# A change to a kernel

A Trainium2 kernel in raw Bass. Each change is traced through the code before it is run; then its result is given, and at the end why.

## The inputs

From the reference program:

~~~python
kernel_name = 'mk_xattn_ffn_d1_seqx_r8_b68cb5'
~~~

The reference program's inputs, by name, type and shape:

~~~text
x: float32 [8, 256, 128]
ctx_1024: float32 [8, 256, 128]
L0_xattn_W_Q: float32 [128, 128]
L0_xattn_W_K: float32 [128, 128]
L0_xattn_W_V: float32 [128, 128]
L0_xattn_W_O: float32 [128, 128]
L0_ffn_Wr: float32 [128, 8]
L0_ffn_br: float32 [8]
L0_ffn_W1: float32 [8, 128, 256]
L0_ffn_b1: float32 [8, 256]
L0_ffn_W2: float32 [8, 256, 128]
L0_ffn_b2: float32 [8, 128]
~~~

## The kernel

This version passes the check below. Parts that the changes do not touch are left out, as marked.

~~~python
from contextlib import ExitStack
import concourse.bass as bass
from concourse import mybir
F32 = mybir.dt.float32
F32R = mybir.dt.float32r
BF16 = mybir.dt.bfloat16
U32 = mybir.dt.uint32
I32 = mybir.dt.int32
ALU = mybir.AluOpType
ACT = mybir.ActivationFunctionType
AX = mybir.AxisListType
# ... lines 12 to 18 stand in the diff
def build(nc, x, ctx_t, w_attn, wr, br, w_experts, out):
    B, S, D = x.shape
    H, DH = 8, D // 8
    E = br.shape[0]
    HID = 2 * D
    TT = S // P
    NT = B * TT
    HC = HID // P
    PAIRS = H // 2
    UNITS = TT * TT
    HQ = H * P
    BANK = 512
# ... lines 31 to 35 left out
    group_of = {b: g for g, members in enumerate(GROUPS) for b in members}
    region = [len(members) * S for members in GROUPS]
    tiles = [2 * len(members) * TT + E - 1 for members in GROUPS]
    first_tile = [sum(tiles[:g]) for g in range(len(GROUPS))]
    MAXT = -(-max(tiles) // 4) * 4
    BUFS, Y_BUFS, H_BUFS = 6, 6, 3
    with ExitStack() as stack:
        def sb(name, shape, dt=F32):
            return stack.enter_context(nc.sbuf_tensor(name, shape, dt))
        def ps(name, shape, dt=F32):
            return stack.enter_context(nc.psum_tensor(name, shape, dt))
        def sem(name):
            return stack.enter_context(nc.semaphore(name))
        ident = sb("ident", [P, P])
        neg_ident = sb("neg_ident", [P, P], F32R)
# ... lines 51 to 57 stand in the diff
        e_row = [sb(f"e_row{g}", [P, E]) for g in range(len(GROUPS))]
        neg_half = sb("neg_half", [P, 2 * B])
# ... lines 60 to 63 left out
        x_all = sb("x_all", [P, NT, D])
        ctxT = sb("ctxT", [P, B, S])
        ln1_stats = sb("ln1_stats", [P, NT, 6])
        ln1_mv = sb("ln1_mv", [P, NT, 2])
        ln1_var = sb("ln1_var", [P, NT])
        ln1_rstd = sb("ln1_rstd", [P, NT])
        ln1_neg = sb("ln1_neg", [P, NT])
        ln1_off = sb("ln1_off", [P, NT])
        minus_one = sb("minus_one", [P, NT])
# ... lines 73 to 78 left out
        v_pad = sb("v_pad", [P, 3, TT, H, 32])
# ... lines 80 to 105 left out
        chosen = sb("chosen", [P, NT, E], BF16)
# ... lines 107 to 109 left out
        pos = sb("pos", [P, 2, NT], U32)
        xg = [nc.dram_tensor(f"xg{g}", (E * region[g], ROW), F32, kind="Internal").ap() for g in range(len(GROUPS))]
        ytok = nc.dram_tensor("ytok", (2 * B * S, D), F32, kind="Internal").ap()
        count = sb("count", [P, E])
        past_k = sb("past_k", [P, E, E])
# ... lines 115 to 135 stand in the diff
        xgT = sb("xgT", [P, 3, P])
        hT = sb("hT", [P, H_BUFS, HC, P])
        y = sb("y", [P, Y_BUFS, D])
        ids = sb("ids", [P, Y_BUFS], U32)
        gap_exp = sb("gap_exp", [P, NT])
        gap_exp1 = sb("gap_exp1", [P, NT])
        gate1 = sb("gate1", [P, NT])
        gate2 = sb("gate2", [P, NT])
# ... lines 144 to 147 left out
        kv_ps = ps("kv_ps", [P, BANK])
        post_ps = ps("post_ps", [P, BANK])
        h_ps = ps("h_ps", [P, BANK])
        xy_ps = ps("xy_ps", [P, BANK])
        wq_in, small_in, x0_in, x1_in, x_in, ctx_in, ctx_rest_in = (
            sem("wq_in"), sem("small_in"), sem("x0_in"), sem("x1_in"), sem("x_in"), [sem("ctx0_in"), sem("ctx1_in")], sem("ctx_rest_in"))
        ident_zeroed, ident_made, pool_made, neg_ident_made = (
# ... lines 155 to 157 left out
        v_zeroed, q_zeroed = sem("v_zeroed"), [sem("q_zeroed0"), sem("q_zeroed1")]
        ln1_step, ln1_var_made, ln1_rstd_made, xn_made = (
# ... lines 160 to 164 left out
        k_stack_in, q_stack_in = [sem("k_stack_in0"), sem("k_stack_in1")], [sem("q_stack_in0"), sem("q_stack_in1")]
        v_done, v_taken = sem("v_done"), sem("v_taken")
        scores_done, max_made, shifted, exp_made = (
            sem("scores_done"), sem("max_made"), sem("shifted"), sem("exp_made"))
        sum_step = sem("sum_step")
        sum_made = [sem(f"sum_made{u}") for u in range(UNITS)]
        log_made, rcp_made, attn_made = sem("log_made"), sem("rcp_made"), sem("attn_made")
        av_done, heads_taken, wo_done, x1_made = (
            sem("av_done"), sem("heads_taken"), sem("wo_done"), sem("x1_made"))
        ln2_step, ln2_var_made, ln2_neg_made, ln2_rstd_made, x1n_made, xrow_made = (
            sem("ln2_step"), sem("ln2_var_made"), sem("ln2_neg_made"), sem("ln2_rstd_made"), sem("x1n_made"), sem("xrow_made"))
        ln1_off_step, ln1_off_made, ln2_off_made = (
            sem("ln1_off_step"), sem("ln1_off_made"), sem("ln2_off_made"))
        k_low_done, q_low_done = sem("k_low_done"), sem("q_low_done")
        x1T_done, x1T_taken, logits_done, logits_made = (
# ... lines 180 to 187 stand in the diff
        xg_done, xgT_taken, h_done, relu_made, y_done, ids_made, y_made = (
            sem("xg_done"), sem("xgT_taken"), sem("h_done"), sem("relu_made"), sem("y_done"), sem("ids_made"), sem("y_made"))
        y_sent = [sem(f"y_sent{k}") for k in range(Y_BUFS)]
        gap_exp_made, gate_step, gates_made = sem("gap_exp_made"), sem("gate_step"), sem("gates_made")
        y_in_here = [sem(f"y_in_here{k}") for k in range(4)]
        y1_added, out_made, stored = sem("y1_added"), sem("out_made"), [sem(f"stored{k}") for k in range(4)]
        def wait(eng, semaphore, n):
            if n > 0:
                eng.wait_ge(semaphore, n)
        def group_end(b):
            return b == GROUPS[group_of[b]][-1]
        def group_at(n):
            g = max(g for g in range(len(GROUPS)) if n >= first_tile[g])
            return g, n - first_tile[g]
# ... lines 202 to 218 stand in the diff
            return h_ps[:, 0:P] if b < EARLY else e_rcp[:, u, :]
        def hidden(n):
# ... lines 221 to 223 left out
        def xgT_ps(n):
            if roomy(n):
                return score_ps[:, 1, n % 2 * BANK:n % 2 * BANK + P]
            return kv_ps[:, 0:P]
# ... lines 228 to 230 left out
            return xy_ps[:, 0:P]
        SLOTS = UNITS * B
# ... lines 233 to 238 stand in the diff
            def spill_k(b):
                sp.wait_ge(k_hi_made, b + 1)
                sp.wait_ge(k_lo_made, b + 1)
                for part, spilled in enumerate((k_spilled, k_spilled2)):
                    src = k_parts[:, part, :].bitcast(F32).unsqueeze(1).to_broadcast([P, 2, S])
# ... lines 244 to 248 left out
            def load_k_stack(b):
                sp.wait_ge(k_spilled, 16 * (b + 1))
                sp.wait_ge(k_spilled2, 16 * (b + 1))
                wait(sp, scores_done, UNITS * (b - 1))
# ... lines 253 to 277 left out
            def load_tile(n):
                g, at = group_at(n)
                if at == 0:
                    sp.wait_ge(where_made, g + 1)
                    known[g, 0] = places(g, 0)
                    sp.wait_ge(sent[g], 16 * 2 * TT * len(GROUPS[g]))
                wait(sp, y_made, n - BUFS + 1)
                rows, weights = known[g, at // 4]
                sp.dma_start(xt[:, n % BUFS, :], xg[g][bass.ds(rows[at % 4], P), :]).then_inc(xt_in[n % BUFS], 16)
                sp.dma_start(wb[:, n % BUFS, :], w_experts[bass.ds(weights[at % 4], P), :]).then_inc(wb_in[n % BUFS], 16)
                if at % 4 == 3 and at + 1 < tiles[g]:
                    known[g, at // 4 + 1] = places(g, at + 1)
# ... lines 290 to 305 left out
            def turn(n):
# ... lines 307 to 309 left out
                if b + 2 < B:
                    if u == 1:
                        spill_k(b + 2)
                    if u == 2:
                        load_k_stack(b + 2)
# ... lines 315 to 325 stand in the diff
            spill_k(0)
            spill_q(0)
# ... lines 328 to 334 left out
            for g in range(len(GROUPS)):
# ... lines 336 to 353 left out
        def _(pe):
# ... lines 355 to 370 left out
            def transpose_xn(b):
# ... lines 372 to 374 left out
                for t in range(TT):
                    mm = nc.tensor.transpose(kv_ps[:, t * P:(t + 1) * P], xn[:, b % 3, t, :], ident[:])
# ... lines 377 to 380 left out
            def project_v(b):
# ... lines 382 to 384 left out
                for t in range(TT):
                    mm = nc.tensor.matmul(kv_ps[:, t * P:(t + 1) * P], ctxT[:, b, t * P:(t + 1) * P],
                                          w_qkvo[:, 2, :], start=True, stop=True)
                mm.then_inc(v_done, 1)
            def scores(b, u):
# ... lines 390 to 394 left out
                for j in range(PAIRS):
                    mm = nc.tensor.matmul(
# ... lines 397 to 400 left out
            def subtract_max(b, u):
                pe.wait_ge(max_made, UNITS * b + u + 1)
                m4 = shift_m[:, u % 2, :].unsqueeze(1).to_broadcast([P, BANK // P, P])
                for half in range(2):
                    mm = nc.tensor.matmul(score_ps[:, u % 2, half * BANK:(half + 1) * BANK], neg_ident[:], m4,
                                          start=False, stop=True, skip_group_check=True)
                mm.then_inc(shifted, 1)
            def head_sum(b, u):
# ... lines 409 to 412 left out
                for h in range(H):
                    mm = nc.tensor.matmul(xy_ps[:, 0:P], ident[:], e_sb[:, u, h * P:(h + 1) * P],
                                          start=(h == 0), stop=(h == H - 1))
                mm.then_inc(sum_made[u], 1)
            def attend_values(b):
# ... lines 418 to 422 left out
                for odd in range(2):
                    for kt in range(TT):
                        for g in range(PAIRS):
                            h = 2 * g + odd
                            mm = nc.tensor.matmul(post_ps[32 * g:32 * g + 32, 0:S], v_pad[:, b % 3, kt, h, :],
                                                  attn[:, b % 2, kt, h, :], start=(odd == 0 and kt == 0),
                                                  stop=(odd == 1 and kt == TT - 1))
                mm.then_inc(av_done, 1)
            def project_out(b):
                pe.wait_ge(heads_taken, b + 1)
                for t in range(TT):
                    mm = nc.tensor.matmul(post_ps[:, t * P:(t + 1) * P], headsT[:, t * P:(t + 1) * P],
                                          w_qkvo[:, 3, :], start=True, stop=True)
                mm.then_inc(wo_done, 1)
            def transpose_x1(b):
                pe.wait_ge(x1_made, b + 1)
                pe.wait_ge(x1n_made, b + 1)
                for t in range(TT):
# ... lines 441 to 446 stand in the diff
                                          start=True, stop=True)
# ... lines 448 to 453 stand in the diff
                                 start=True, stop=False, skip_group_check=True)
                for t in range(head, at):
                    nc.tensor.matmul(post_ps[:, 32:32 + TT * E], ones[:], chosen[:, t:t + 1, :].to_broadcast([P, TT, E]),
                                     start=False, stop=False, skip_group_check=True)
                nc.tensor.matmul(post_ps[:, 32 + E:32 + 2 * E], ones[:], chosen[:, at, :], start=False, stop=True,
                                 skip_group_check=True).then_inc(rank_done, 1)
                if group_end(b):
                    pe.wait_ge(slot_made, b + 1)
                    for t in range(head, at + TT):
                        mm = nc.tensor.matmul(post_ps[:, 64:64 + E], ones[:], chosen[:, t, :], start=(t == head),
                                              stop=(t == at + TT - 1), skip_group_check=True)
                    mm.then_inc(rank_done, 1)
            def transpose_tile(n):
                pe.wait_ge(xt_in[n % BUFS], 16 * (n // BUFS + 1))
                if roomy(n):
                    pe.wait_ge(exp_made, UNITS * B)
# ... lines 470 to 476 stand in the diff
                pe.wait_ge(wb_in[n % BUFS], 16 * (n // BUFS + 1))
                pe.wait_ge(xgT_taken, n + 1)
                pe.wait_ge(attn_made, UNITS * EARLY)
                wait(pe, relu_made, n - 1 if roomy(n) and roomy(n - 1) else n)
                for c in range(HC):
                    mm = nc.tensor.matmul(hidden(n)[:, c * P:(c + 1) * P], wb[:, n % BUFS, c * P:(c + 1) * P],
                                          xgT[:, n % 3, :], start=True, stop=True)
                mm.then_inc(h_done, 1)
            def expert_down(n):
                pe.wait_ge(relu_made, n + 1)
                wait(pe, y_made, n - 1 if roomy(n) and roomy(n - 1) else n)
                pe.wait_ge(log_made, UNITS * EARLY)
                for c in range(HC):
# ... lines 490 to 509 stand in the diff
                elif u == 2:
                    if 0 <= old < B:
                        rank(old)
                elif u == 3:
# ... lines 514 to 517 left out
                if u == 0:
                    if 0 <= old < B:
# ... lines 520 to 525 left out
                elif u == 2:
# ... lines 527 to 530 left out
                else:
                    if 0 <= done < B:
# ... lines 533 to 548 stand in the diff
            transpose_xn(0)
            project_q(0)
# ... lines 551 to 553 left out
            scores(0, 0)
            scores(0, 1)
# ... lines 556 to 567 stand in the diff
                act.wait_ge(done, b + 1)
                nc.scalar.activation(dst, src, ACT.Copy).then_inc(made, 1)
# ... lines 570 to 576 stand in the diff
                op.then_inc(xn_made, 1)
# ... lines 578 to 582 left out
            def take_k_lo(b):
                act.wait_ge(k_low_done, b - 1)
                nc.scalar.activation(k_parts[:, 1, :], kv_ps[:, 0:S], ACT.Copy).then_inc(k_lo_made, 1)
            def take_q_lo(b):
                act.wait_ge(q_low_done, b - 1)
                nc.scalar.activation(q_parts[:, 1, :], kv_ps[:, 0:S], ACT.Copy).then_inc(q_lo_made, 1)
            def take_k_hi(b):
                wait(act, k_spilled, 16 * b)
# ... lines 591 to 617 left out
            def take_heads(b):
                wait(act, wo_done, b)
                take(headsT[:], post_ps[:, 0:S], av_done, b, heads_taken)
            def take_x1T(b):
                wait(act, logits_done, b)
                take(x1T[:], post_ps[:, 0:S], x1T_done, b, x1T_taken)
            def take_xgT(n):
                wait(act, h_done, n - 2)
                take(xgT[:, n % 3, :], xgT_ps(n), xg_done, n, xgT_taken)
            def relu(n):
                act.wait_ge(h_done, n + 1)
                wait(act, y_done, n - H_BUFS + 1)
                for c in range(HC):
# ... lines 631 to 646 stand in the diff
                nc.scalar.activation(gap_exp[:, at], gap[:, at], ACT.Exp).then_inc(gap_exp_made, 1)
            def turn(n):
                b, u = divmod(n, UNITS)
                old, done, coming = b - 2, b - 1, b + 2
                if u == 0:
                    if 0 <= old < B:
                        make_x1n(old)
                elif u == 1:
                    if coming < B:
                        take_k_lo(coming)
                elif u == 3:
# ... lines 658 to 663 left out
                if u == 0 and 0 <= old < B:
# ... lines 665 to 672 stand in the diff
                    if b + 3 < B:
                        make_xn(b + 3)
                elif u == 1:
                    if coming < B:
                        take_xnT(coming)
                elif u == 2:
                    if coming < B:
                        take_q_hi(coming)
# ... lines 681 to 688 stand in the diff
            act.dma_start(x_all[:, TT:2 * TT, :], x_rows[:, TT:2 * TT, :]).then_inc(x1_in, 16)
            act.dma_start(ctxT[:, 1, :], ctx_t[1]).then_inc(ctx_in[1], 16)
            act.dma_start(x_all[:, 2 * TT:NT, :], x_rows[:, 2 * TT:NT, :]).then_inc(x_in, 16)
            act.dma_start(wr_sb[:], wr).then_inc(small_in, 16)
            act.dma_start(br_sb[:], br.unsqueeze(0).to_broadcast([P, E])).then_inc(small_in, 16)
# ... lines 694 to 702 left out
            for n in range(UNITS * PERIODS + 1):
# ... lines 704 to 711 stand in the diff
                for t in range(lo, hi):
                    op = nc.vector.bn_stats(ln1_stats[:, t, :], x_all[:, t, :])
                op.then_inc(ln1_step, 1)
                dve.wait_ge(ln1_step, 2 * at + 1)
                for t in range(lo, hi):
                    op = nc.vector.bn_aggr(ln1_mv[:, t, :], ln1_stats[:, t, :])
                op.then_inc(ln1_step, 1)
                dve.wait_ge(ln1_step, 2 * at + 2)
                nc.vector.tensor_scalar(ln1_var[:, lo:hi], ln1_mv[:, lo:hi, 1], EPS, None, ALU.add).then_inc(ln1_var_made, 1)
            def ln1_end(b, at):
                dve.wait_ge(ln1_rstd_made, at + 1)
# ... lines 723 to 757 left out
            def head_sum(b, u):
# ... lines 759 to 761 left out
                nc.vector.tensor_reduce(e_sum[:, u, :], e_sb[:, u, :].rearrange("p (h q) -> p q h", h=H),
                                        AX.X, ALU.add).then_inc(sum_made[u], 1)
            def normalize(b, u):
                kt, qt = u // TT, u % TT
                dve.wait_ge(rcp_made, UNITS * b + u + 1)
                if u == 0:
                    wait(dve, av_done, b - 1)
                nc.vector.tensor_tensor(attn[:, b % 2, kt, :, qt * P:(qt + 1) * P],
                                        e_sb[:, u, :].rearrange("p (h q) -> p h q", h=H),
                                        rcp_at(b, u).unsqueeze(1).to_broadcast([P, H, P]),
# ... lines 772 to 777 stand in the diff
                dve.wait_ge(logits_made, b + 1)
# ... lines 779 to 785 left out
                nc.vector.tensor_tensor(gap[:, TT * b:TT * b + TT], top8[:, :, 1], top8[:, :, 0],
                                        ALU.subtract).then_inc(gap_made, 1)
# ... lines 788 to 790 left out
                for c in range(2):
                    nc.vector.tensor_tensor(onehot[:, c], iota8[:].unsqueeze(1).to_broadcast([P, TT, E]),
                                            top2_at[:, c, :].unsqueeze(2).to_broadcast([P, TT, E]),
                                            ALU.is_equal).then_inc(router_step, 1)
                dve.wait_ge(router_step, at + 5)
                nc.vector.tensor_tensor(chosen[:, TT * b:TT * b + TT, :], onehot[:, 0], onehot[:, 1],
                                        ALU.add).then_inc(chosen_made, 1)
            def take_rank(b):
                g = group_of[b]
                dve.wait_ge(rank_done, b + 1 + sum(1 for c in range(b) if group_end(c)))
                nc.vector.tensor_tensor(slot[:], post_ps[:, 32:32 + TT * E].rearrange("p (t e) -> p t e", e=E),
                                        e_row[g][:].unsqueeze(1).to_broadcast([P, TT, E]), ALU.add).then_inc(slot_made, 1)
            def place_rows(b):
                dve.wait_ge(slot_made, b + 1)
                for c in range(2):
                    nc.vector.tensor_tensor(slot_of[:, c], onehot[:, c], slot[:], ALU.mult).then_inc(slot_step, 1)
                dve.wait_ge(slot_step, 3 * b + 2)
# ... lines 808 to 860 stand in the diff
                    dve.wait_ge(skip_made, g + 1)
                wait(dve, y_sent[n % Y_BUFS], 16 * (n // Y_BUFS))
                dve.wait_ge(xt_in[n % BUFS], 16 * (n // BUFS + 1))
                nc.vector.tensor_tensor(ids[:, n % Y_BUFS:n % Y_BUFS + 1], xt[:, n % BUFS, D:D + 1].bitcast(U32), skip[g][:, at:at + 1],
# ... lines 865 to 870 stand in the diff
                nc.vector.tensor_scalar(gap_exp1[:, at], gap_exp[:, at], 1.0, None, ALU.add).then_inc(gate_step, 1)
# ... lines 872 to 874 left out
                nc.vector.tensor_tensor(gate2[:, at], gate1[:, at], gap_exp[:, at], ALU.mult).then_inc(gates_made, 1)
            def combine(b):
                g = group_of[b]
                dve.wait_ge(y_in_here[b % 4], 32 * (b // 4 + 1))
                dve.wait_ge(gates_made, g + 1)
                wait(dve, stored[b % 4], 16 * (b // 4))
# ... lines 881 to 887 left out
                for t in range(TT):
                    at = TT * b + t
                    op = nc.vector.scalar_tensor_tensor(out=y_out[:, b % 4, t, :], in0=y_in[:, b % 4, 1, t, :],
                                                        scalar=gate2[:, at:at + 1], in1=with_y1[:, b % 2, t, :],
                                                        op0=ALU.mult, op1=ALU.add)
                op.then_inc(out_made, 1)
            def turn(n):
                b, u = divmod(n, UNITS)
# ... lines 896 to 905 stand in the diff
                    choose_experts(old)
                if u == 2 and 0 <= old < B:
# ... lines 908 to 926 stand in the diff
            dve.wait_ge(x1_in, 16)
# ... lines 928 to 938 stand in the diff
            for n in range(tiles[0], tiles[0] + 8):
                give_y(n)
            make_gates(0)
            make_gates(1)
            for k, n in enumerate(range(tiles[0] + 8, sum(tiles))):
                if k % 2 == 0 and k // 2 < len(GROUPS[0]):
                    combine(GROUPS[0][k // 2])
                give_y(n)
            for b in GROUPS[1]:
                combine(b)
        @block.gpsimd
        def _(pool):
            def ln1_rstd_of(lo, hi, at):
# ... lines 952 to 957 stand in the diff
                at = 2 * pool_sums(UNITS * b + u)
                pool.wait_ge(exp_made, UNITS * b + u + 1)
                e = e_sb[:, u, :]
                nc.gpsimd.tensor_tensor(half_sum[:], e[:, 0:HQ // 2], e[:, HQ // 2:HQ], ALU.add).then_inc(sum_step, 1)
                pool.wait_ge(sum_step, at + 1)
                nc.gpsimd.tensor_tensor(quarter_sum[:], half_sum[:, 0:HQ // 4], half_sum[:, HQ // 4:HQ // 2],
                                        ALU.add).then_inc(sum_step, 1)
                pool.wait_ge(sum_step, at + 2)
                nc.gpsimd.tensor_tensor(e_sum[:, u, :], quarter_sum[:, 0:P], quarter_sum[:, P:2 * P],
                                        ALU.add).then_inc(sum_made[u], 1)
            def ln2_end(b):
                pool.wait_ge(ln2_var_made, b + 1)
                wait(pool, x1n_made, b)
# ... lines 971 to 987 left out
            def send_y(n):
                pool.wait_ge(ids_made, n + 1)
                pool.wait_ge(y_made, n + 1)
# ... lines 991 to 996 stand in the diff
                    ln2_end(b - 2)
                if u == 3 and 0 <= b - 2 < B:
                    send_rows(b - 2, 0)
                if u == 0 and 0 <= b - 3 < B:
# ... lines 1001 to 1010 stand in the diff
            pool.wait_ge(ident_zeroed, 1)
            nc.gpsimd.affine_select(out=ident[:], in_=ident[:], compare_op=ALU.not_equal, fill=1.0, base=0,
                                    pattern=[[-1, P]], channel_multiplier=1).then_inc(ident_made, 1)
            pool.wait_ge(neg_half_made, 2)
            ln1_rstd_of(0, TT, 0)
            ln1_rstd_of(TT, 2 * TT, 1)
# ... lines 1017 to 1021 left out
            nc.gpsimd.affine_select(out=before[:], in_=ones[:], compare_op=ALU.is_gt, fill=0.0, base=0,
                                    pattern=[[1, P]], channel_multiplier=-1).then_inc(const_step, 1)
            nc.gpsimd.affine_select(out=tri[:], in_=tri[:], compare_op=ALU.is_ge, fill=0.0, base=0,
# ... lines 1025 to 1049 stand in the diff
            for n in range(UNITS * PERIODS + 1):
                turn(n)
            for n in range(tiles[0], sum(tiles)):
                send_y(n)
def kernel(x, ctx_1024, L0_xattn_W_Q, L0_xattn_W_K, L0_xattn_W_V, L0_xattn_W_O, L0_ffn_Wr, L0_ffn_br,
# ... lines 1055 to 1058 left out
    E, HID = L0_ffn_b1.shape
# ... lines 1060 to 1084 left out
~~~

## The check

Each version is built for the chip and then run in the instruction-level simulator with its race detector on. The run must end, and the outputs must be finite and agree with the reference within bounds. A version can fail by a data race, a semaphore race, a deadlock, NaN or inf, wrong values, a read of memory that it has not written, or a refusal by the build. The simulator fills memory that was never written with NaN and refuses most reads of bytes that still belong to an earlier tile.

## Change 1, to the kernel above

~~~diff
--- before.py
+++ after.py
@@ -12,7 +12,7 @@
 P = 128
 EPS = 1e-5
 GROUPS = ((0, 1, 2, 3), (4, 5, 6, 7))
-FFN_BEATS = {25: 1, 26: 1, 27: 2, 28: 2, 29: 2, 30: 2, 31: 2, 32: 2, 33: 2, 34: 1, 35: 1, 36: 1, 37: 1, 38: 2, 39: 1}
+FFN_STEPS = {26: 2, 27: 2, 28: 2, 29: 2, 30: 2, 31: 2, 32: 2, 33: 2, 34: 1, 35: 1, 36: 2, 37: 2, 38: 2, 39: 1}
 EARLY = 6
 HEAD_SUMS = (("pool", "pe", "pool", "pe"),) * EARLY + (("pool", "dve", "pool", "dve"),) * 2
 NOWHERE = 1 << 16
@@ -51,7 +51,6 @@
         before = sb("before", [P, P], BF16)
         ones = sb("ones", [P, P], BF16)
         iota8 = sb("iota8", [P, E])
-        iota_tile = sb("iota_tile", [P, MAXT])
         row_no = sb("row_no", [P, 1])
         tri = sb("tri", [P, E, E])
         at_k = sb("at_k", [P, E])
@@ -115,21 +114,19 @@
         n_tiles = sb("n_tiles", [P, E])
         below = sb("below", [P, E, E])
         upto = sb("upto", [P, E])
-        passed = sb("passed", [P, MAXT, E])
-        passed_tiles = sb("passed_tiles", [P, MAXT, E])
-        is_e = sb("is_e", [P, MAXT, E])
-        n_is_e = sb("n_is_e", [P, MAXT, E])
-        e_of = sb("e_of", [P, MAXT])
-        done_before = sb("done_before", [P, MAXT])
-        n_of = sb("n_of", [P, MAXT])
-        k128 = sb("k128", [P, MAXT])
-        start_raw = sb("start_raw", [P, MAXT])
-        e_base = sb("e_base", [P, MAXT])
-        where_f = sb("where_f", [P, 2, MAXT])
-        neg_dup = sb("neg_dup", [P, MAXT])
+        passed = sb("passed", [P, E])
+        passed_tiles = sb("passed_tiles", [P, E])
+        n_is_e = sb("n_is_e", [P, E])
+        e_of = sb("e_of", [P, 1])
+        done_before = sb("done_before", [P, 1])
+        n_of = sb("n_of", [P, 1])
+        k128 = sb("k128", [P, 1])
+        start_raw = sb("start_raw", [P, 1])
+        e_base = sb("e_base", [P, 1])
+        neg_dup = sb("neg_dup", [P, 1])
+        where_f = sb("where_f", [P, 3])
+        where = [sb(f"where{g}", [P, 2, MAXT], I32) for g in range(len(GROUPS))]
         is_dup = sb("is_dup", [P, MAXT])
-        skip_f = sb("skip_f", [P, MAXT])
-        where = [sb(f"where{g}", [P, 2, MAXT], I32) for g in range(len(GROUPS))]
         skip = [sb(f"skip{g}", [P, MAXT], U32) for g in range(len(GROUPS))]
         xt = sb("xt", [P, BUFS, ROW])
         wb = sb("wb", [P, BUFS, WCOLS])
@@ -180,8 +177,9 @@
             sem("x1T_done"), sem("x1T_taken"), sem("logits_done"), sem("logits_made"))
         router_step, chosen_made, rank_done, slot_made, slot_step, pos_made = (
             sem("router_step"), sem("chosen_made"), sem("rank_done"), sem("slot_made"), sem("slot_step"), sem("pos_made"))
-        gap_made, count_made, table_step, where_made, skip_made = (
-            sem("gap_made"), sem("count_made"), sem("table_step"), sem("where_made"), sem("skip_made"))
+        gap_made, count_made, table_step, where_done, where_made = (
+            sem("gap_made"), sem("count_made"), sem("table_step"), sem("where_done"), sem("where_made"))
+        table_made, dup_step, skip_made = sem("table_made"), sem("dup_step"), sem("skip_made")
         filled = [sem(f"filled{g}") for g in range(len(GROUPS))]
         sent = [sem(f"sent{g}") for g in range(len(GROUPS))]
         xt_in, wb_in = [sem(f"xt_in{k}") for k in range(BUFS)], [sem(f"wb_in{k}") for k in range(BUFS)]
@@ -202,17 +200,22 @@
         def last_of_group(n):
             g, at = group_at(n)
             return first_tile[g] + tiles[g] - 1
-        def beats_in(i):
-            start = sum(FFN_BEATS.get(j, 0) for j in range(i))
-            return range(start, start + FFN_BEATS.get(i, 0))
-        FREE = sum(FFN_BEATS.values())
-        assert FREE == tiles[0]
+        def steps_before(i):
+            return sum(FFN_STEPS.get(j, 0) for j in range(i))
+        def steps_in(i):
+            return range(steps_before(i), steps_before(i + 1))
+        FREE = tiles[0]
+        assert steps_before(UNITS * (B + 2)) == tiles[0] + 2
+        def tile_at(step, lag):
+            g = 0 if step < tiles[0] + 2 else 1
+            at = step - lag - (tiles[0] + 2) * g
+            return first_tile[g] + at if 0 <= at < tiles[g] else None
         def roomy(n):
             return n >= FREE
-        def mid_beat(i):
-            return beats_in(i)[0:1]
-        def late_beats(i):
-            return beats_in(i)[1:]
+        def mid_step(i):
+            return steps_in(i)[0:1]
+        def late_steps(i):
+            return steps_in(i)[1:]
         def sum_by(b, u):
             return HEAD_SUMS[b][u]
         def rcp_at(b, u):
@@ -233,6 +236,10 @@
         PERIODS = B + 2
         def pool_sums(n):
             return sum(1 for k in range(n) if sum_by(k // UNITS, k % UNITS) == "pool")
+        def table_ps(g):
+            return kv_ps if g == 0 else post_ps
+        TABLE_TURNS = (UNITS * (GROUPS[0][-1] + 3), UNITS * (GROUPS[1][-1] + 2) + 3)
+        FIRST_LOADS = min(FFN_STEPS) - 1
         block = stack.enter_context(nc.Block())
         @block.sync
         def _(sp):
@@ -315,11 +322,12 @@
                     if u == 3:
                         spill_q(b + 2)
                         load_q_stack(b + 2)
-                ready = beats_in(n)
-                if ready:
-                    first = ready.start + BUFS if ready.start else 0
-                    for m in range(min(first, tiles[0]), min(ready.stop + BUFS, tiles[0])):
-                        load_tile(m)
+                for m in range(loads_before(n), loads_before(n + 1)):
+                    load_tile(m)
+            def loads_before(i):
+                if i <= FIRST_LOADS:
+                    return 0
+                return min(tiles[0], max(BUFS, steps_before(i) + 4))
             x_rows = x.rearrange("b (t p) d -> p (b t) d", p=P)
             sp.dma_start(x_all[:, 0:TT, :], x_rows[:, 0:TT, :]).then_inc(x0_in, 16)
             sp.dma_start(ctxT[:, 0, :], ctx_t[0]).then_inc(ctx_in[0], 16)
@@ -441,6 +449,8 @@
                     mm = nc.tensor.transpose(post_ps[:, t * P:(t + 1) * P], xrow[:, TT * b + t, 0, 0:D], ident[:])
                 mm.then_inc(x1T_done, 1)
             def route(b):
+                if b == 0:
+                    pe.wait_ge(small_in, 32)
                 pe.wait_ge(x1T_taken, b + 1)
                 for t in range(TT):
                     mm = nc.tensor.matmul(post_ps[:, t * E:(t + 1) * E], x1T[:, t * P:(t + 1) * P], wr_sb[:],
@@ -448,6 +458,8 @@
                 mm.then_inc(logits_done, 1)
             def rank(b):
                 g = group_of[b]
+                if b == 0:
+                    pe.wait_ge(pool_made, 1)
                 pe.wait_ge(chosen_made, b + 1)
                 at, head = TT * b, TT * GROUPS[g][0]
                 nc.tensor.matmul(post_ps[:, 32:32 + TT * E], before[:], chosen[:, at:at + TT, :].rearrange("p t e -> p (t e)"),
@@ -470,7 +482,7 @@
                     pe.wait_ge(log_made, UNITS * B)
                     wait(pe, xgT_taken, n - 1)
                 else:
-                    pe.wait_ge(v_taken, B)
+                    pe.wait_ge(skip_made, 1)
                     wait(pe, xgT_taken, n)
                 nc.tensor.transpose(xgT_ps(n), xt[:, n % BUFS, 0:D], ident[:]).then_inc(xg_done, 1)
             def expert_up(n):
@@ -490,20 +502,28 @@
                     mm = nc.tensor.matmul(y_ps(n), hT[:, n % H_BUFS, c, :], wb[:, n % BUFS, W2_AT + c * D:W2_AT + (c + 1) * D],
                                           start=(c == 0), stop=(c == HC - 1))
                 mm.then_inc(y_done, 1)
-            def beat(n):
-                last = last_of_group(n)
-                if group_at(n)[1] == 0:
-                    transpose_tile(n)
-                    transpose_tile(n + 1)
-                    expert_up(n)
-                if n + 2 <= last:
-                    transpose_tile(n + 2)
-                if n + 1 <= last:
-                    expert_up(n + 1)
-                expert_down(n)
+            def place_table(g):
+                pe.wait_ge(table_made, g + 1)
+                if g == 0:
+                    pe.wait_ge(v_taken, B)
+                for c in range(3):
+                    mm = nc.tensor.matmul(table_ps(g)[:, c * MAXT:(c + 1) * MAXT], where_f[:, c:c + 1].to_broadcast([P, P]),
+                                          ident[:, 0:MAXT], start=True, stop=True)
+                mm.then_inc(where_done, 1)
+            def step(k):
+                if tile_at(k, 0) is not None:
+                    transpose_tile(tile_at(k, 0))
+                if tile_at(k, 1) is not None:
+                    expert_up(tile_at(k, 1))
+                if tile_at(k, 2) is not None:
+                    expert_down(tile_at(k, 2))
             def turn(n):
                 b, u = divmod(n, UNITS)
                 old, done, coming = b - 2, b - 1, b + 2
+                if n == TABLE_TURNS[0]:
+                    place_table(0)
+                elif n == TABLE_TURNS[1]:
+                    place_table(1)
                 if u == 1:
                     if coming < B:
                         low_k(coming)
@@ -533,16 +553,16 @@
                         project_out(done)
                     if coming < B:
                         project_v(coming)
-                for m in mid_beat(n):
-                    beat(m)
+                for k in mid_step(n):
+                    step(k)
                 if n + 2 < SLOTS:
                     scores((n + 2) // UNITS, (n + 2) % UNITS)
                 if u == 0 and 0 <= old < B:
                     route(old)
                 if n < SLOTS:
                     head_sum(b, u)
-                for m in late_beats(n):
-                    beat(m)
+                for k in late_steps(n):
+                    step(k)
             pe.wait_ge(ident_made, 1)
             pe.wait_ge(wq_in, 16)
             project_k(0)
@@ -556,12 +576,10 @@
             project_v(0)
             project_v(1)
             pe.wait_ge(neg_ident_made, 1)
-            pe.wait_ge(small_in, 32)
-            pe.wait_ge(pool_made, 1)
             for n in range(UNITS * PERIODS + 1):
                 turn(n)
-            for n in range(tiles[0], sum(tiles)):
-                beat(n)
+            for k in range(tiles[0] + 2, sum(tiles) + 4):
+                step(k)
         @block.scalar
         def _(act):
             def take(dst, src, done, b, made):
@@ -570,7 +588,7 @@
             def normalise(dst, src, off, rstd, t):
                 return nc.scalar.activation(dst, src, ACT.Identity, bias=off[:, t:t + 1], scale=rstd[:, t:t + 1])
             def make_xn(b):
-                act.wait_ge(ln1_off_made, 1)
+                act.wait_ge(ln1_off_made, 1 if b == 2 else 2)
                 wait(act, xnT_done, b - 2)
                 for t in range(TT * b, TT * b + TT):
                     op = normalise(xn[:, b % 3, t - TT * b, :], x_all[:, t, :], ln1_off, ln1_rstd, t)
@@ -631,16 +649,11 @@
                     op = nc.scalar.activation(hT[:, n % H_BUFS, c, :], hidden(n)[:, c * P:(c + 1) * P], ACT.Relu,
                                               bias=wb[:, n % BUFS, B1_AT + c:B1_AT + c + 1])
                 op.then_inc(relu_made, 1)
-            def beat(n):
-                last = last_of_group(n)
-                if group_at(n)[1] == 0:
-                    take_xgT(n)
-                    take_xgT(n + 1)
-                    relu(n)
-                if n + 2 <= last:
-                    take_xgT(n + 2)
-                if n + 1 <= last:
-                    relu(n + 1)
+            def step(k):
+                if tile_at(k, 0) is not None:
+                    take_xgT(tile_at(k, 0))
+                if tile_at(k, 1) is not None:
+                    relu(tile_at(k, 1))
             def gates_exp(g):
                 act.wait_ge(gap_made, GROUPS[g][-1] + 1)
                 at = slice(TT * GROUPS[g][0], TT * GROUPS[g][-1] + TT)
@@ -665,8 +678,8 @@
                     take_x1T(old)
                 if 0 < n <= SLOTS:
                     invert_sum((n - 1) // UNITS, (n - 1) % UNITS)
-                for m in mid_beat(n):
-                    beat(m)
+                for k in mid_step(n):
+                    step(k)
                 if u == 0:
                     if coming < B:
                         take_k_hi(coming)
@@ -681,8 +694,8 @@
                 else:
                     if coming < B:
                         take_v(coming)
-                for m in late_beats(n):
-                    beat(m)
+                for k in late_steps(n):
+                    step(k)
             act.dma_start(w_qkvo[:], w_attn).then_inc(wq_in, 16)
             nc.scalar.preload_act_table_set("natural_log_exp_and_others")
             x_rows = x.rearrange("b (t p) d -> p (b t) d", p=P)
@@ -704,8 +717,8 @@
                 turn(n)
             gates_exp(0)
             gates_exp(1)
-            for n in range(tiles[0], sum(tiles)):
-                beat(n)
+            for k in range(tiles[0] + 2, sum(tiles) + 4):
+                step(k)
         @block.vector
         def _(dve):
             def ln1(lo, hi, at):
@@ -772,6 +785,9 @@
                                         ALU.mult).then_inc(attn_made, 1)
             def choose_experts(b):
                 at = 5 * b
+                if b == 0:
+                    dve.wait_ge(small_in, 32)
+                    dve.wait_ge(pool_made, 1)
                 dve.wait_ge(logits_done, b + 1)
                 nc.vector.tensor_tensor(logits[:], post_ps[:, 0:TT * E].rearrange("p (t e) -> p t e", e=E),
                                         br_sb[:].unsqueeze(1).to_broadcast([P, TT, E]), ALU.add).then_inc(logits_made, 1)
@@ -808,53 +824,52 @@
                 nc.vector.tensor_reduce(pos_f[:], slot_of[:], AX.X, ALU.add).then_inc(slot_step, 1)
                 dve.wait_ge(slot_step, 3 * b + 3)
                 nc.vector.tensor_copy(pos[:, :, TT * b:TT * b + TT], pos_f[:]).then_inc(pos_made, 1)
+            def take_count(g):
+                dve.wait_ge(rank_done, GROUPS[g][-1] + 1 + g + 1)
+                nc.vector.tensor_copy(count[:], post_ps[:, 64:64 + E]).then_inc(count_made, 1)
             def make_table(g):
                 steps = iter(range(TABLE_STEPS * g + 1, TABLE_STEPS * (g + 1) + 1))
-                n = MAXT
                 def made(op):
                     op.then_inc(table_step, 1)
                     dve.wait_ge(table_step, next(steps))
-                def over_tiles(a):
-                    return a.unsqueeze(1).to_broadcast([P, n, E])
-                def over_experts(a):
-                    return a.unsqueeze(2).to_broadcast([P, n, E])
-                dve.wait_ge(rank_done, GROUPS[g][-1] + 1 + g + 1)
-                nc.vector.tensor_copy(count[:], post_ps[:, 64:64 + E]).then_inc(count_made, 1)
                 dve.wait_ge(count_made, g + 1)
                 made(nc.vector.tensor_tensor(past_k[:], count[:].unsqueeze(2).to_broadcast([P, E, E]),
                                              at_k[:].unsqueeze(1).to_broadcast([P, E, E]), ALU.is_gt))
                 made(nc.vector.tensor_reduce(n_tiles[:], past_k[:], AX.X, ALU.add))
                 made(nc.vector.tensor_tensor(below[:], tri[:], n_tiles[:].unsqueeze(1).to_broadcast([P, E, E]), ALU.mult))
                 made(nc.vector.tensor_reduce(upto[:], below[:], AX.X, ALU.add))
-                made(nc.vector.tensor_tensor(passed[:, 0:n, :], over_experts(iota_tile[:, 0:n]), over_tiles(upto[:]), ALU.is_ge))
-                nc.vector.tensor_tensor(passed_tiles[:, 0:n, :], passed[:, 0:n, :], over_tiles(n_tiles[:]),
-                                        ALU.mult).then_inc(table_step, 1)
+                nc.vector.tensor_scalar(passed[:], upto[:], row_no[:, 0:1], None, ALU.is_le).then_inc(table_step, 1)
                 next(steps)
-                made(nc.vector.tensor_reduce(e_of[:, 0:n], passed[:, 0:n, :], AX.X, ALU.add))
-                made(nc.vector.tensor_reduce(done_before[:, 0:n], passed_tiles[:, 0:n, :], AX.X, ALU.add))
-                nc.vector.tensor_tensor(is_e[:, 0:n, :], over_experts(e_of[:, 0:n]), over_tiles(iota8[:]),
-                                        ALU.is_equal).then_inc(table_step, 1)
+                made(nc.vector.scalar_tensor_tensor(out=passed_tiles[:], in0=upto[:], scalar=row_no[:, 0:1], in1=n_tiles[:],
+                                                    op0=ALU.is_le, op1=ALU.mult))
+                nc.vector.tensor_reduce(e_of[:], passed[:], AX.X, ALU.add).then_inc(table_step, 1)
                 next(steps)
-                made(nc.vector.tensor_tensor(k128[:, 0:n], iota_tile[:, 0:n], done_before[:, 0:n], ALU.subtract))
-                nc.vector.tensor_tensor(n_is_e[:, 0:n, :], is_e[:, 0:n, :], over_tiles(count[:]), ALU.mult).then_inc(table_step, 1)
+                made(nc.vector.tensor_reduce(done_before[:], passed_tiles[:], AX.X, ALU.add))
+                nc.vector.scalar_tensor_tensor(out=n_is_e[:], in0=iota8[:], scalar=e_of[:, 0:1], in1=count[:],
+                                               op0=ALU.is_equal, op1=ALU.mult).then_inc(table_step, 1)
                 next(steps)
-                made(nc.vector.tensor_scalar(k128[:, 0:n], k128[:, 0:n], float(P), None, ALU.mult))
-                made(nc.vector.tensor_reduce(n_of[:, 0:n], n_is_e[:, 0:n, :], AX.X, ALU.add))
-                nc.vector.tensor_scalar(e_base[:, 0:n], e_of[:, 0:n], float(E - 1), float(region[g]), ALU.min,
-                                        ALU.mult).then_inc(table_step, 1)
+                made(nc.vector.tensor_scalar(k128[:], done_before[:], row_no[:, 0:1], float(-P), ALU.subtract, ALU.mult))
+                nc.vector.tensor_reduce(n_of[:], n_is_e[:], AX.X, ALU.add).then_inc(table_step, 1)
                 next(steps)
-                made(nc.vector.scalar_tensor_tensor(out=start_raw[:, 0:n], in0=n_of[:, 0:n], scalar=float(-P), in1=k128[:, 0:n],
+                made(nc.vector.tensor_scalar(e_base[:], e_of[:], float(E - 1), float(region[g]), ALU.min, ALU.mult))
+                made(nc.vector.scalar_tensor_tensor(out=start_raw[:], in0=n_of[:], scalar=float(-P), in1=k128[:],
                                                     op0=ALU.add, op1=ALU.min))
-                nc.vector.scalar_tensor_tensor(out=where_f[:, 0, 0:n], in0=start_raw[:, 0:n], scalar=0.0, in1=e_base[:, 0:n],
-                                               op0=ALU.max, op1=ALU.add).then_inc(table_step, 1)
-                next(steps)
-                made(nc.vector.tensor_scalar(where_f[:, 1, 0:n], e_of[:, 0:n], float(E - 1), float(P), ALU.min, ALU.mult))
-                nc.vector.tensor_copy(where[g][:, :, 0:n], where_f[:, :, 0:n]).then_inc(where_made, 1)
-                made(nc.vector.scalar_tensor_tensor(out=neg_dup[:, 0:n], in0=start_raw[:, 0:n], scalar=0.0, in1=k128[:, 0:n],
-                                                    op0=ALU.max, op1=ALU.subtract))
-                made(nc.vector.tensor_scalar(is_dup[:, 0:n], neg_dup[:, 0:n], row_no[:, 0:1], 0.0, ALU.add, ALU.is_lt))
-                made(nc.vector.tensor_tensor(skip_f[:, 0:n], is_dup[:, 0:n], passed[:, 0:n, E - 1], ALU.max))
-                nc.vector.tensor_scalar(skip[g][:, 0:n], skip_f[:, 0:n], float(NOWHERE), None, ALU.mult).then_inc(skip_made, 1)
+                wait(dve, where_done, g)
+                nc.vector.tensor_scalar(where_f[:, 1:2], e_of[:], float(E - 1), float(P), ALU.min, ALU.mult)
+                nc.vector.scalar_tensor_tensor(out=neg_dup[:], in0=start_raw[:], scalar=0.0, in1=k128[:],
+                                               op0=ALU.max, op1=ALU.subtract).then_inc(table_step, 1)
+                nc.vector.scalar_tensor_tensor(out=where_f[:, 0:1], in0=start_raw[:], scalar=0.0, in1=e_base[:],
+                                               op0=ALU.max, op1=ALU.add)
+                dve.wait_ge(table_step, next(steps))
+                nc.vector.scalar_tensor_tensor(out=where_f[:, 2:3], in0=passed[:, E - 1:E], scalar=float(-NOWHERE),
+                                               in1=neg_dup[:], op0=ALU.mult, op1=ALU.add).then_inc(table_made, 1)
+            def take_table(g):
+                dve.wait_ge(where_done, g + 1)
+                nc.vector.tensor_copy(where[g][:], table_ps(g)[:, 0:2 * MAXT].rearrange("p (c n) -> p c n", c=2)).then_inc(where_made, 1)
+                nc.vector.tensor_scalar(is_dup[:], table_ps(g)[:, 2 * MAXT:3 * MAXT], row_no[:, 0:1], 0.0, ALU.add,
+                                        ALU.is_lt).then_inc(dup_step, 1)
+                dve.wait_ge(dup_step, g + 1)
+                nc.vector.tensor_scalar(skip[g][:], is_dup[:], float(NOWHERE), None, ALU.mult).then_inc(skip_made, 1)
             def give_y(n):
                 g, at = group_at(n)
                 if at == 0:
@@ -865,6 +880,9 @@
                                         ALU.max).then_inc(ids_made, 1)
                 dve.wait_ge(y_done, n + 1)
                 nc.vector.tensor_tensor(y[:, n % Y_BUFS, :], y_ps(n), wb[:, n % BUFS, B2_AT:B2_AT + D], ALU.add).then_inc(y_made, 1)
+            def give_step(k):
+                if tile_at(k, 2) is not None:
+                    give_y(tile_at(k, 2))
             def make_gates(g):
                 at = slice(TT * GROUPS[g][0], TT * GROUPS[g][-1] + TT)
                 dve.wait_ge(gap_exp_made, g + 1)
@@ -896,10 +914,12 @@
                 old, done = b - 2, b - 1
                 if 0 < n < SLOTS:
                     head_max(b, u)
+                if n == 1:
+                    ln1(3 * TT, NT, 3)
                 if 0 < n <= SLOTS:
                     head_sum((n - 1) // UNITS, (n - 1) % UNITS)
-                for m in late_beats(n - 1):
-                    give_y(m)
+                for k in late_steps(n - 1):
+                    give_step(k)
                 if 2 <= n < SLOTS + 2:
                     normalize((n - 2) // UNITS, (n - 2) % UNITS)
                 if u == 1 and 0 <= old < B:
@@ -908,19 +928,26 @@
                     take_rank(old)
                     place_rows(old)
                     if group_end(old):
-                        make_table(group_of[old])
+                        take_count(group_of[old])
+                    if old == GROUPS[1][-1]:
+                        make_table(1)
                 if u == 3 and 0 <= done < B:
                     add_residual(done)
                     ln2(done)
-                for m in mid_beat(n):
-                    give_y(m)
+                if n == TABLE_TURNS[0] - 1:
+                    make_table(0)
+                elif n == TABLE_TURNS[0]:
+                    take_table(0)
+                elif n == TABLE_TURNS[1]:
+                    take_table(1)
+                for k in mid_step(n):
+                    give_step(k)
             TABLE_STEPS = 20
             nc.vector.memset(q_stack[:, 0].bitcast(F32), 0.0).then_inc(q_zeroed[0], 1)
             dve.wait_ge(x0_in, 16)
             ln1(0, TT, 0)
             ln1_end(0, 0)
             k_lo(0)
-            nc.vector.memset(v_pad[:], 0.0).then_inc(v_zeroed, 1)
             q_lo(0)
             dve.wait_ge(ident_made, 1)
             nc.vector.tensor_scalar(neg_ident[:], ident[:], -1.0, None, ALU.mult).then_inc(neg_ident_made, 1)
@@ -928,11 +955,10 @@
             ln1(TT, 2 * TT, 1)
             ln1_end(1, 1)
             k_lo(1)
+            nc.vector.memset(v_pad[:], 0.0).then_inc(v_zeroed, 1)
             q_lo(1)
             dve.wait_ge(x_in, 16)
-            ln1(2 * TT, NT, 2)
-            dve.wait_ge(small_in, 32)
-            dve.wait_ge(pool_made, 1)
+            ln1(2 * TT, 3 * TT, 2)
             head_max(0, 0)
             for n in range(UNITS * PERIODS + 1):
                 turn(n)
@@ -952,6 +978,14 @@
                 pool.wait_ge(ln1_var_made, at + 1)
                 nc.gpsimd.tensor_tensor(ln1_rstd[:, lo:hi], ln1_var[:, lo:hi], neg_half[:, lo:hi],
                                         ALU.pow).then_inc(ln1_rstd_made, 1)
+            def ln1_rest(lo, hi, at):
+                ln1_rstd_of(lo, hi, at)
+                nc.gpsimd.tensor_tensor(ln1_neg[:, lo:hi], ln1_mv[:, lo:hi, 0], minus_one[:, lo:hi],
+                                        ALU.mult).then_inc(ln1_off_step, 1)
+                pool.wait_ge(ln1_off_step, at - 1)
+                pool.wait_ge(ln1_rstd_made, at + 1)
+                nc.gpsimd.tensor_tensor(ln1_off[:, lo:hi], ln1_neg[:, lo:hi], ln1_rstd[:, lo:hi],
+                                        ALU.mult).then_inc(ln1_off_made, 1)
             def head_sum(b, u):
                 if sum_by(b, u) != "pool":
                     return
@@ -991,6 +1025,9 @@
                 nc.gpsimd.indirect_dma_start(
                     ytok, bass.IndirectOffsetOnAxis(ap=ids[:, n % Y_BUFS:n % Y_BUFS + 1], axis=0), y[:, n % Y_BUFS, :], None,
                     bounds_check=2 * B * S - 1, oob_is_err=False).then_inc(y_sent[n % Y_BUFS], 16)
+            def send_step(k):
+                if tile_at(k, 2) is not None:
+                    send_y(tile_at(k, 2))
             def turn(n):
                 b, u = divmod(n, UNITS)
                 if u == 0 and 0 <= b - 2 < B:
@@ -1001,10 +1038,10 @@
                     send_rows(b - 3, 1)
                 if n < SLOTS:
                     head_sum(b, u)
-                for m in late_beats(n - 1):
-                    send_y(m)
-                for m in mid_beat(n):
-                    send_y(m)
+                for k in late_steps(n - 1):
+                    send_step(k)
+                for k in mid_step(n):
+                    send_step(k)
             nc.gpsimd.memset(neg_half[:], -0.5).then_inc(neg_half_made, 1)
             nc.gpsimd.memset(minus_one[:], -1.0).then_inc(neg_half_made, 1)
             nc.gpsimd.memset(ident[:], 0.0).then_inc(ident_zeroed, 1)
@@ -1025,25 +1062,20 @@
                                     pattern=[[1, E], [-1, E]], channel_multiplier=0).then_inc(const_step, 1)
             nc.gpsimd.iota(fill[:, D:D + 1].bitcast(I32), pattern=[[0, 1]], base=NOWHERE,
                            channel_multiplier=1).then_inc(const_step, 1)
-            ln1_rstd_of(2 * TT, NT, 2)
-            nc.gpsimd.tensor_tensor(ln1_neg[:, 2 * TT:NT], ln1_mv[:, 2 * TT:NT, 0], minus_one[:, 2 * TT:NT],
-                                    ALU.mult).then_inc(ln1_off_step, 1)
-            pool.wait_ge(ln1_off_step, 1)
-            pool.wait_ge(ln1_rstd_made, 3)
-            nc.gpsimd.tensor_tensor(ln1_off[:, 2 * TT:NT], ln1_neg[:, 2 * TT:NT], ln1_rstd[:, 2 * TT:NT],
-                                    ALU.mult).then_inc(ln1_off_made, 1)
+            ln1_rest(2 * TT, 3 * TT, 2)
+            ln1_rest(3 * TT, NT, 3)
             for n in range(2 * B):
                 c, b = n // B, n % B
                 op = nc.gpsimd.iota(xrow[:, TT * b:TT * b + TT, c, D].bitcast(I32), pattern=[[P, TT]],
                                     base=c * B * S + b * S, channel_multiplier=1)
             op.then_inc(ids_placed, 1)
-            for e in range(E):
-                nc.gpsimd.memset(iota8[:, e:e + 1], float(e))
-                nc.gpsimd.memset(at_k[:, e:e + 1], float(e * P))
-                for g in range(len(GROUPS)):
-                    nc.gpsimd.memset(e_row[g][:, e:e + 1], float(e * region[g]))
-            nc.gpsimd.iota(iota_tile[:], pattern=[[1, MAXT]], base=0, channel_multiplier=0,
+            nc.gpsimd.iota(iota8[:], pattern=[[1, E]], base=0, channel_multiplier=0,
                            allow_small_or_imprecise_dtypes=True)
+            nc.gpsimd.iota(at_k[:], pattern=[[P, E]], base=0, channel_multiplier=0,
+                           allow_small_or_imprecise_dtypes=True)
+            for g in range(len(GROUPS)):
+                nc.gpsimd.iota(e_row[g][:], pattern=[[region[g], E]], base=0, channel_multiplier=0,
+                               allow_small_or_imprecise_dtypes=True)
             nc.gpsimd.iota(row_no[:], pattern=[[0, 1]], base=0, channel_multiplier=1,
                            allow_small_or_imprecise_dtypes=True).then_inc(pool_made, 1)
             pool.wait_ge(ids_placed, 1)
~~~

### Trace

1. The diff in order.
- `FFN_BEATS` becomes `FFN_STEPS`, the pipeline schedule.
- `iota_tile` is removed; table buffers shrink to `[P, 1]` or `[P, E]`; `where_f` becomes `[P, 3]`; `is_e` and `skip_f` go.
- New semaphores `where_done`, `table_made`, `dup_step`.
- `steps_before`, `tile_at`, `table_ps` (kv_ps or post_ps), `TABLE_TURNS`, `FIRST_LOADS`.
- sp: `loads_before` drives `load_tile`.
- PE: `small_in` and `pool_made` waits move into `route(0)` and `rank(0)`; `transpose_tile` waits on `skip_made`; `place_table`, `step`.
- ACT: `make_xn` waits on 1 or 2; `step`.
- DVE: waits move into `choose_experts(0)`; `take_count`, a rewritten `make_table`, `take_table`; `ln1(3 * TT, NT, 3)` moves to turn 1; the `v_pad` memset moves.
- Pool: `ln1_rest` twice; iota replaces the memsets.

2. Constants. `UNITS = TT * TT`, and `FFN_STEPS` runs to key 39, so with B=8 the assert's argument `UNITS * (B + 2)` is 40 for TT=2. The schedule sums to 16 (26..33) + 2 (34, 35) + 6 (36..38) + 1 (39) = 25. With E=8, `tiles[0]` is 2*4*2+7 = 23, and 23+2 = 25, so the assert holds. `MAXT` = 24, and three columns of 24 make 72 floats, 288 bytes, inside one bank.

3. Is `tile_at` continuous? Step 0 gives tile 0 at lag 0. Step 12 gives tiles 12, 11 and 10. Step 24 gives None, None and 22. Step 25 opens group 1 with tile 23; the last, step 49, gives lag 2 at=22, tile 45. All 46 tiles are covered on each engine.

4. Does the loader precede its consumers? `FIRST_LOADS` = 25. `loads_before(25)` = 0 and `loads_before(26)` = 6, so turn 25 loads tiles 0..5. At turn 26, min(23, max(6, 2+4)) = 6 adds none. Turn 27 reaches 8. Turn 39 ends at 23. `load_tile(n)` waits on `y_made` n-5, and tiles up to that index belong to earlier steps. That closes.

5. LN1 split. DVE issues `ln1(2*TT, 3*TT, 2)`, whose waits are 5 and 6 on `ln1_step`, then at turn 1 index 3 with waits 7 and 8. Increments total two per call, so 8 is reached. Pool `ln1_rest(..., 3)` waits `ln1_off_step` at-1 = 2 and `ln1_rstd_made` 4, both met by its own increments. ACT's `make_xn(2)` needs offsets for tiles 4 and 5, covered by count 1; later ones wait 2. Pool is blocked until DVE's turn 1, but DVE's first `pool_made` wait is in `choose_experts(0)` at turn 9, so no cycle shows there.

6. Constants by iota. `iota8`, `at_k` and `e_row` are written on Pool before the `row_no` iota, which raises `pool_made`. The engine of the last increment is the same for all, and DVE waits `pool_made` in `choose_experts(0)` before `take_rank` or the tables. `at_k` step P gives e*128, as the memsets did.

7. Table reads inside group 0. Turn 22 has b=5, u=2, old=3: `take_count(0)`. Turn 23 = `TABLE_TURNS[0] - 1` runs `make_table(0)`. `passed_tiles` reads `upto` and `n_tiles`, both waited at steps 4 and 2. `n_is_e` reads `e_of`, whose increment (7) lies under the wait for 8 at `done_before`. `start_raw` reads `n_of` (11), closed by the wait for 12 at `e_base`. The `where_f` writes of columns 1 and 0 carry no increment, but column 2 follows on the same queue and raises `table_made`; the Trainium skill gives VectorE as strict FIFO.

8. PSUM for the table. Group 0 uses `kv_ps` at turn 24, where b=6 and coming=8, so no projection remains, and `place_table(0)` waits `v_taken` B. The first tile transpose into `kv_ps` waits `skip_made` 1, which follows both DVE reads of `kv_ps`. `table_ps(1)` is `post_ps` at turn 39; `take_count(1)` read columns 64..71 before `table_made` can rise. DVE reads one PSUM input per instruction. Both close on the printed lines.

9. Do the step counts in `make_table` still match `TABLE_STEPS`? The iterator is `range(TABLE_STEPS * g + 1, TABLE_STEPS * (g + 1) + 1)`, and `TABLE_STEPS = 20` appears as an unchanged line. The old body's increments: past_k 1, n_tiles 2, below 3, upto 4, passed 5, passed_tiles 6, e_of 7, done_before 8, is_e 9, k128 10, n_is_e 11, k128 12, n_of 13, e_base 14, start_raw 15, where_f twice 16 and 17, neg_dup 18, is_dup 19, skip_f 20. That matched 20 exactly.

10. The new body: past_k 1, n_tiles 2, below 3, upto 4, passed 5, passed_tiles 6, e_of 7, done_before 8, n_is_e 9, k128 10, n_of 11, e_base 12, start_raw 13, neg_dup 14. The last `dve.wait_ge(table_step, next(steps))` takes 14. The `where_f` writes do not raise `table_step`; column 2 raises `table_made`. Group 0 therefore leaves the semaphore at 14 and ends normally.

11. Group 1 runs in turn 38 (b=9, old=7). Its iterator starts at 21. The first `made(...)` for `past_k` raises `table_step` from 14 to 15, then DVE waits for at least 21. The remaining increments of this body stand behind that wait on the same engine. `take_table` raises `dup_step`, not `table_step`, and `take_count` raises `count_made`. No printed line elsewhere raises `table_step`. DVE stops at 15 of 21.

12. What follows: PE at turn 39 enters `place_table(1)` and waits `table_made` 2, which DVE never raises. `where_made` 2 also never comes, so sp stalls at group 1's first load. The last group's tiles and outputs are never made.

13. Weighing: the earlier places close on their printed lines. The missed constant stops DVE on every schedule, whatever the data, after group 0's table has passed correctly. The forecast is a hang in the second table build, with 15 held against a wait of 21.

Verdict before the run: it deadlocks (chance of passing: 2 in 100).

### Result

The version deadlocked.

~~~text
DeadlockException: Deadlock detected!
simulate(): machine quiescent with 18 timeline(s) still parked — deadlock:
  core 0 I-2831: parked on SemWait { wait: SyncWait { sync_type: semaphore, id: 206, ant_name: Some("y_made"), wait_mode: sem_ge_imm, wait_value: Some(21), wait_reg: None }, receive_overhead_ns: 12 }
  core 0 I-3847: parked on SemWait { wait: SyncWait { sync_type: semaphore, id: 200, ant_name: Some("xg_done"), wait_mode: sem_ge_imm, wait_value: Some(24), wait_reg: None }, receive_overhead_ns: 8 }
  core 0 I-4648: parked on SemWait { wait: SyncWait { sync_type: semaphore, id: 178, ant_name: Some("table_step"), wait_mode: sem_ge_imm, wait_value: Some(21), wait_reg: None }, receive_overhead_ns: 7 }
[cut]
~~~

## Trying a fix

Steps 10 and 11 found it. The message's `table_step` wait for 21 is the first wait of `make_table(1)`, behind a semaphore holding 15. The `y_made` 21 and `xg_done` 24 waits are consequences. The leftover line is `TABLE_STEPS = 20`; it must be 14. The message is cut.

~~~diff
--- before.py
+++ after.py
@@ -943,5 +943,5 @@
                 for k in mid_step(n):
                     give_step(k)
-            TABLE_STEPS = 20
+            TABLE_STEPS = 14
             nc.vector.memset(q_stack[:, 0].bitcast(F32), 0.0).then_inc(q_zeroed[0], 1)
             dve.wait_ge(x0_in, 16)
~~~

Each table build raises `table_step` 14 times. With 14, group 0 waits up to 14 and group 1 starts at 15 and ends at 28, so every wait matches its increment and `table_made` reaches 2. No memory or semaphore is added. The remaining risk is what the hang hid: `place_table(1)` in `post_ps`, the second `take_table`, and group 1's tiles, whose PSUM places rest partly on left-out lines. The printed waits there look sound. Chance of passing: 90 in 100.

The patched version passed the check.

The run confirms that with 14 the second table build ends and the outputs agree; the patched version was not run on a chip. The patch cures the fault and gives up nothing of the change. The cause's "the first wait of `make_table(1)`" is false: `dve.wait_ge(count_made, g + 1)` comes before it, so the printed wait is the first on `table_step`. The forecast's look at group 1's PSUM places rested partly on left-out lines.

## Why change 1 failed

`make_table` numbers its waits with `range(TABLE_STEPS * g + 1, TABLE_STEPS * (g + 1) + 1)`, so `TABLE_STEPS` has to equal the `table_step` increments of one call. The rule comes from the code's arithmetic; before the change the body had as many increments as the constant said. A chip would be expected to hang too: the Trainium skill's page on debugging hangs names unsatisfiable semaphore waits as a cause.

The trace in hindsight. Steps 9 to 11 decided it.

Step 12 is false where it says "PE at turn 39 enters `place_table(1)`". `expert_down(21)` is in step 23, a late step of turn 38, and waits for `y_made` 21. That needs `give_y(20)`, in step 22, which DVE issues in turn 38 after the blocked `make_table(1)`. PE therefore stops in turn 38, likely at the printed `y_made` wait. Step 12's sp stall rests partly on left-out lines.

The patched version's pass in the simulator bears out the closings of steps 3 to 8 there; it settles nothing about the chip.

To carry over. When a rewrite removes or adds semaphore increments in a helper called several times with waits offset by a per-call constant, recount the increments of one call against that constant, and run the second call, since the first starts from zero and can pass.
